# A change to a kernel

A Trainium2 kernel in raw Bass. Each change is traced through the code before it is run; then its result is given, and at the end why.

## The inputs

From the reference program:

~~~python
kernel_name = 'mk_conv_preact_d4_conv_nhwc96_e064d3'
~~~

The reference program's inputs, by name, type and shape:

~~~text
x: float32 [8, 64, 64, 96]
L0_conv_in_proj_w: float32 [384, 96]
L0_conv_conv_w: float32 [192, 1, 3, 3]
L0_conv_conv_b: float32 [192]
L0_conv_x_proj_w: float32 [4, 48, 192]
L0_conv_dt_proj_w: float32 [4, 192, 16]
L0_conv_dt_proj_b: float32 [4, 192]
L0_conv_A_logs: float32 [768, 16]
L0_conv_Ds: float32 [768]
L0_conv_ln_gamma: float32 [192]
L0_conv_ln_beta: float32 [192]
L0_conv_out_proj_w: float32 [96, 192]
L1_conv_in_proj_w: float32 [384, 96]
L1_conv_conv_w: float32 [192, 1, 3, 3]
L1_conv_conv_b: float32 [192]
L1_conv_x_proj_weight: float32 [4, 38, 192]
L1_conv_dt_projs_weight: float32 [4, 192, 6]
L1_conv_dt_projs_bias: float32 [4, 192]
L1_conv_A_logs: float32 [768, 16]
L1_conv_Ds: float32 [768]
L1_conv_out_norm_w: float32 [192]
L1_conv_out_norm_b: float32 [192]
L1_conv_out_proj_w: float32 [96, 192]
L2_conv_in_proj_w: float32 [384, 96]
L2_conv_conv_w: float32 [192, 1, 3, 3]
L2_conv_conv_b: float32 [192]
L2_conv_x_proj_w: float32 [4, 38, 192]
L2_conv_dt_projs_w: float32 [4, 192, 6]
L2_conv_dt_projs_b: float32 [4, 192]
L2_conv_A_logs: float32 [4, 192, 16]
L2_conv_Ds: float32 [4, 192]
L2_conv_ln_g: float32 [192]
L2_conv_ln_b: float32 [192]
L2_conv_out_proj_w: float32 [96, 192]
L3_conv_W_in: float32 [384, 96]
L3_conv_conv_w: float32 [192, 3]
L3_conv_conv_b: float32 [192]
L3_conv_W_x: float32 [38, 192]
L3_conv_W_dt: float32 [192, 6]
L3_conv_b_dt: float32 [192]
L3_conv_A_log: float32 [192, 16]
L3_conv_D: float32 [192]
L3_conv_W_out: float32 [96, 192]
~~~

## The kernel

This version passes the check below. Parts that the changes do not touch are left out, as marked.

~~~python
from contextlib import ExitStack
import numpy as np
import concourse.bass as bass
from concourse import mybir
F32 = mybir.dt.float32
BF16 = mybir.dt.bfloat16
ALU = mybir.AluOpType
ACT = mybir.ActivationFunctionType
P = 128
NBATCH, SIDE, DM = 8, 64, 96
L = SIDE * SIDE
DI = 2 * DM
NS = 16
RMAX = 16
PAIRS = NBATCH // 2
TILES = 3
BANK = 512
BANKS_L = L // BANK
ROWS_PER_BANK = BANK // SIDE
CH = 1024
HALVES = CH // BANK
NCH = L // CH
PAD = SIDE + 2
GN_EPS = LN_EPS = 1e-5
KINDS = ["cross", "snake", "cross", "causal"]
DIRS = {"cross": 4, "snake": 4, "causal": 1}
SEQS = {"cross": 2, "snake": 2, "causal": 1}
STEPS = TILES * NS
QUADS, GROUP = 4, 32
UNITS = STEPS // 2
TILE_UNITS = UNITS // TILES
PAIRS_OF_GROUPS = UNITS // QUADS
# ... lines 33 to 51 stand in the diff
        return [(slice(0, SIDE), natural[:, a:b, :])]
    lo, hi = SIDE - 1 - a, SIDE - 1 - b
    flipped = natural[:, lo:(hi if hi >= 0 else None):-1, 1::2]
    return [(slice(0, None, 2), natural[:, a:b, 0::2]), (slice(1, None, 2), flipped)]
def column_order(kind, image):
    if kind != "snake":
        return [(slice(0, SIDE), image.rearrange("p h w -> p w h"))]
    return [(slice(0, None, 2), image[:, 0::2, :].rearrange("p h w -> p w h")),
            (slice(1, None, 2), image[:, 1::2, ::-1].rearrange("p h w -> p w h"))]
def both_orders(kind, image, col):
    if kind != "snake":
        return [(col[:, :, :], image.rearrange("p h w -> p w h"))]
    E, O, down, odd = slice(0, None, 2), slice(1, None, 2), slice(SIDE - 1, None, -2), slice(SIDE - 2, None, -2)
    parts = [(E, E, E, E), (O, E, down, O), (O, O, O, odd), (E, O, odd, down)]
    return [(col[:, cw, ch], image[:, h, w].rearrange("p h w -> p w h")) for cw, ch, h, w in parts]
def stage_semaphores(nc, ctx, names):
    return {n: ctx.enter_context(nc.semaphore(n)) for n in names.split()}
# ... lines 69 to 72 left out
def to_channels_stage(nc, T, x_in, x_t):
    names = ("tokens_in0 tokens_in1 transposed copied tokens_used stored0 stored1")
    blocks = L // P
    BANKS = 4
    with ExitStack() as ctx:
        sem = stage_semaphores(nc, ctx, names)
        tokens = [ctx.enter_context(nc.sbuf_tensor(f"tokens{j}", [P, blocks, DM], F32)) for j in range(2)]
        chan = [ctx.enter_context(nc.sbuf_tensor(f"chan{j}", [DM, L], F32)) for j in range(2)]
        ps = ctx.enter_context(nc.psum_tensor("ps_t", [P, BANKS, BANK], F32))
        tokens_in, stored = [sem["tokens_in0"], sem["tokens_in1"]], [sem["stored0"], sem["stored1"]]
        with nc.Block() as block:
# ... lines 84 to 99 left out
            def _(pe):
                for b in range(NBATCH):
                    pe.wait_ge(tokens_in[b % 2], 16 * (b // 2 + 1))
                    for c in range(BANKS_L):
# ... lines 104 to 106 left out
                        for j in range(4):
                            mm = pe.transpose(ps[0:DM, n % BANKS, j * P:(j + 1) * P], tokens[b % 2][:, 4 * c + j, :],
                                              T["ident"][:, :])
                            if j == 3:
                                mm.then_inc(sem["transposed"], 1)
                    pe.wait_ge(sem["transposed"], (b + 1) * BANKS_L)
                    pe.sem_inc(sem["tokens_used"], 1)
# ... lines 114 to 124 left out
def setup_stage(nc, T, W, layers, neg_a):
    names = ("logs_in exp_done neg_done stored")
    with ExitStack() as ctx:
        sem = stage_semaphores(nc, ctx, names)
        cols = [DIRS[KINDS[n]] * TILES * NS for n in layers]
# ... lines 130 to 151 left out
def expand_stage(nc, kind, T, W, x_t, useq, zgate):
    K = SEQS[kind]
    causal = kind == "causal"
    TAPS = 3 if causal else 9
    PE_TAPS = 0 if causal else 2
# ... lines 157 to 165 left out
    with ExitStack() as ctx:
        sem = stage_semaphores(nc, ctx, names)
        def sb(name, shape, dt=F32):
            return ctx.enter_context(nc.sbuf_tensor(name + W["tag"], shape, dt))
# ... lines 170 to 180 left out
        ps = ctx.enter_context(nc.psum_tensor("ps_e" + W["tag"], [P, 3, BANK], F32))
        psg = ctx.enter_context(nc.psum_tensor("ps_g" + W["tag"], [P, BANK], F32))
        pst = ctx.enter_context(nc.psum_tensor("ps_t" + W["tag"], [P, 2, 2, BANK], F32))
# ... lines 184 to 202 left out
        with nc.Block() as block:
# ... lines 204 to 234 left out
            def _(pe):
# ... lines 236 to 243 left out
                def project(s, which, m, blocks=range(BANKS_L)):
# ... lines 245 to 248 left out
                    for c in blocks:
                        cols = slice(c * BANK, (c + 1) * BANK)
# ... lines 251 to 254 left out
                        bank = ps[:, (m + c) % 3, :]
                        if t != 1:
                            mm = pe.matmul(bank, win[:, o:o + P], xn[half][:, t // 2, cols], start=True, stop=True)
                        else:
                            for b in range(2):
                                mm = pe.matmul(bank[64 * b:64 * b + 64, :], win[:, o + P:o + DI],
                                               xn[half][:, b, cols], start=True, stop=True)
                        mm.then_inc(sem["ps_full"], 1)
                def add_taps(s, j):
# ... lines 264 to 270 left out
                    for a in range(2):
                        r = PIECE_ROWS * j + ROWS_PER_BANK * a
                        for n in range(PE_TAPS):
                            mm = pe.matmul(pst[:, j % 2, a, :], diag[:, t * PE_TAPS + n, :],
# ... lines 275 to 309 left out
            def _(act):
# ... lines 311 to 313 left out
                def normalise(p, half):
                    act.wait_ge(sem["scale_ready"], p + 1)
                    for b in range(2):
                        act.activation(xn[half][:, b, :], xn[half][:, b, :], ACT.Identity, bias=nbias[:, b:b + 1],
                                       scale=rstd[:, b:b + 1]).then_inc(sem["normed"], 1)
# ... lines 319 to 333 left out
                def take_gate(s, m):
                    n = turns.index(("gate", s))
                    slot_free(n)
                    dst = image(ready[n % 2])
# ... lines 338 to 399 left out
            def _(dve):
# ... lines 401 to 422 left out
                def invert(p):
# ... lines 424 to 426 left out
                    dve.scalar_tensor_tensor(out=nbias[:], in0=gmean[:], scalar=-1.0, in1=rstd[:], op0=ALU.mult,
                                             op1=ALU.mult).then_inc(sem["scale_ready"], 1)
                def weight(t, tap):
                    return convw[:, t * TAPS + tap:t * TAPS + tap + 1]
                def begin(s, j):
# ... lines 432 to 447 left out
                    dve.scalar_tensor_tensor(out=image(acc[s % TILES])[:, a:b, :], in0=tap_view(t, PE_TAPS, a, b),
                                             scalar=weight(t, PE_TAPS),
                                             in1=pst[:, j % 2].rearrange("p a (h w) -> p (a h) w", w=SIDE),
                                             op0=ALU.mult, op1=ALU.add).then_inc(sem["started"], 1)
# ... lines 452 to 493 left out
def scan_stage(nc, kind, T, W, useq, neg_a, yseq, bcdram, splitdram):
    K = DIRS[kind]
    both_ways = K > 1
    G = SEQS[kind] * PAIRS
    NC = K * PAIRS * NCH
    BODY_CHUNKS = 2
    BS = BODY_CHUNKS * STEPS
    BODY_TILES = BODY_CHUNKS * TILES
    H_START = 4
    BU = BODY_CHUNKS * UNITS
    BODY_PAIRS = BODY_CHUNKS * PAIRS_OF_GROUPS
    on_pool = [v for v in range(BU) if v % TILE_UNITS in POOL_UNITS]
    PB = len(on_pool)
# ... lines 507 to 514 stand in the diff
        return v // QUADS
    def batch_of(v):
        return v // BATCH_UNITS % 2
    def c_count(v):
        return 64 * (v // BATCH_UNITS + 1)
    def b_count(k):
        return 64 * (k // B_RING + 1)
    def delta_count(j):
        return 128 * (j // DELTA_RING + 1)
    def du_count(j):
        return 128 * (j // DU_RING + 1)
    C_BODY = 64 * 2 * BODY_CHUNKS
    B_BODY = 64 * PB // B_RING
    DELTA_BODY = 128 * BODY_PAIRS // DELTA_RING
    DU_BODY = 128 * BODY_PAIRS // DU_RING
# ... lines 530 to 535 left out
    with ExitStack() as ctx:
        sem = stage_semaphores(nc, ctx, names)
        def sb(name, shape, dt=F32):
            return ctx.enter_context(nc.sbuf_tensor(name + W["tag"], shape, dt))
        def ring(name, n, shape=(P, CH), dt=F32):
            return [sb(f"{name}{j}", list(shape), dt) for j in range(n)]
        pick = sb("pick", [96, 2 * QUADS, P], BF16)
        dd = ring("dd", 2, (P, TILES, P))
        u, wx, wdt = ring("u", 2, (P, TILES, CH)), ring("wx", 2, (P, TILES, 96)), ring("wdt", 2, (32, TILES, P))
        bdt, na, bc = ring("bdt", 2, (P, TILES)), ring("na", 2, (P, TILES * NS)), ring("bc", 2, (96, CH), BF16)
        flat = sb("flat", [P, FLAT])
        split = sb("split", [P, 3, FLAT], BF16)
        rows = sb("rows", [64, CH])
        dts = ring("dts", 2, (32, CH))
        relu, ex, log, excess = (sb(name, [P, CH]) for name in ("relu", "ex", "log", "excess"))
        delta, du, ybuf = sb("delta", [P, CH + 1]), sb("du", [P, CH]), sb("ybuf", [P, CH])
        delta4, du4 = ring("delta4_", DELTA_RING, (P, 2, CH)), ring("du4_", DU_RING, (P, 2, CH + 1))
        decay = ring("decay", DECAY_RING)
        h = ring("h", H_RING, (P, 2, CH + 1))
        c4, b4 = ring("c4_", QUADS), ring("b4_", B_RING)
        made = ring("made", MADE_RING, (P, 2, CH))
        c_in = [sem[f"c_in{j}"] for j in range(QUADS)]
        b_in = [sem[f"b_in{j}"] for j in range(B_RING)]
# ... lines 559 to 566 stand in the diff
        def backward(q):
            return both_ways and q % 2 == 1
        def chunk_and_direction(i, q):
            if not both_ways:
                return i * BODY_CHUNKS + q, (i * BODY_CHUNKS + q) // (PAIRS * NCH)
            if not backward(q):
                return i, i // (PAIRS * NCH)
            return (i // NCH) * NCH + ((i % NCH) * -1 + (NCH - 1)), i // (PAIRS * NCH) + SEQS[kind]
        with nc.Block() as block:
            @block.sync
            def _(sp):
                def load(i, q):
                    C, k = chunk_and_direction(i, q)
                    sp.dma_start(dd[q][:], W["dd"][k]).then_inc(sem["x_full"], 16)
                    sp.dma_start(u[q][:], useq[C].rearrange("t q l -> q t l")).then_inc(sem["x_full"], 16)
                    sp.dma_start(wx[q][:], W["wx"][k]).then_inc(sem["x_full"], 16)
                    sp.dma_start(wdt[q][:], W["wdt"][k]).then_inc(sem["x_full"], 16)
                    sp.dma_start(bdt[q][:], W["bdt"][k]).then_inc(sem["x_full"], 16)
                def load_decay(i, q):
                    sp.dma_start(na[q][:], neg_a[chunk_and_direction(i, q)[1]]).then_inc(sem["na_in"], 16)
                def store_rows(C, q):
                    sp.wait_ge(sem["rows_saved"], C * HALVES + HALVES)
                    sp.dma_start(bcdram[q], rows[:]).then_inc(sem["rows_stored"], 16)
# ... lines 590 to 593 left out
                def store_split(C):
                    sp.wait_ge(sem["split_lo"], C + 1)
                    sp.dma_start(splitdram.rearrange("c (p f) -> p c f", f=FLAT), split[:])\
                        .then_inc(sem["split_stored"], 16)
                def load_bc(C, q):
                    sp.wait_ge(sem["split_stored"], C * 16 + 16)
                    sp.dma_start(bc[q][:], splitdram.rearrange("c (r l) -> (c r) l", l=CH)).then_inc(sem["bc_in"], 16)
                def load_quad(dst, signal, v, base):
                    q = v // UNITS % BODY_CHUNKS
                    for j in range(QUADS):
                        row = base + NS * batch_of(v) + QUADS * (v % QUADS) + j
                        sp.dma_start(dst[GROUP * j:GROUP * j + GROUP, :],
                                     bcdram[q, row:row + 1, :].broadcast_to((GROUP, CH))).then_inc(signal, 16)
                def load_c(v):
                    load_quad(c4[v % QUADS], c_in[v % QUADS], v, 2 * NS)
                def load_b(k):
                    load_quad(b4[k % B_RING], b_in[k % B_RING], on_pool[k % PB] + BU * (k // PB), 0)
                def spread_pair(dst, signal, src, j, at=0):
                    first = 2 * GROUP * (j % 2)
                    for c in range(2):
                        for r in range(QUADS):
                            sp.dma_start(dst[GROUP * r:GROUP * r + GROUP, c, at:at + CH],
                                         src[first + GROUP * c:first + GROUP * c + GROUP, :])\
                                .then_inc(signal, 16)
                def spread_delta(j):
                    spread_pair(delta4[j % DELTA_RING], delta_in[j % DELTA_RING], delta[:, 1:], j)
                def spread_du(j):
                    spread_pair(du4[j % DU_RING], du_in[j % DU_RING], du, j, 1)
                def store_y(i, C0, T_):
                    q, t = T_ // TILES, T_ % TILES
                    sp.wait_ge(sem["y_copied"], C0 * TILES + (T_ + 2))
# ... lines 625 to 631 stand in the diff
                    if v >= BU:
                        return
                    n, T_ = v % TILE_UNITS, v // TILE_UNITS
# ... lines 635 to 644 stand in the diff
                    if n == DU_OUT_AT[1]:
                        spread_du(2 * T_ + 3)
                    if n == DELTA_OUT_AT[0]:
                        sp.wait_ge(sem["delta_ready"], C0 * TILES + (T_ + 2))
                        spread_delta(2 * T_ + 2)
                    if n == DELTA_OUT_AT[1]:
                        spread_delta(2 * T_ + 3)
                def chunk_work(i, C0, v):
                    q, n = v // UNITS, v % UNITS
                    Q = (q + 1) % BODY_CHUNKS
                    I = i if q + 1 < BODY_CHUNKS else (i + 1) % (NC // BODY_CHUNKS)
                    if n == LOAD_AT:
                        sp.wait_ge(sem["reduced"], C0 * UNITS + (q * UNITS + H_RING + REDUCE_LAG - (TILE_UNITS - 1 - SKIP_AT)))
# ... lines 658 to 669 left out
                sp.dma_start(pick[:], W["pick"].bitcast(BF16)).then_inc(sem["pick_in"], 16)
                store_rows(0, 0)
                load_flat(0, 0)
                sp.wait_ge(sem["delta_ready"], 1)
# ... lines 674 to 677 left out
                sp.wait_ge(sem["du_ready"], 1)
                for j in range(2):
                    spread_du(j)
                for k in range(B_RING):
                    load_b(k)
                store_split(0)
                load_bc(0, 0)
                for v in range(Y_STORE + 1):
                    after_gate(0, 0, v)
                with sp.Fori(0, NC // BODY_CHUNKS) as i:
                    C0 = i * BODY_CHUNKS
                    for v in range(Y_STORE + 1, BU + Y_STORE + 1):
# ... lines 690 to 696 stand in the diff
                    sp.wait_ge(sem[name], 16 * (NC + 1))
                bodies = NC // BODY_CHUNKS
                for g in range(QUADS):
                    sp.wait_ge(c_in[g], bodies * C_BODY + c_count(g))
                for k in range(B_RING):
                    sp.wait_ge(b_in[k], bodies * B_BODY + b_count(k))
                for j in range(2):
                    sp.wait_ge(delta_in[j], bodies * DELTA_BODY + delta_count(j))
                    sp.wait_ge(du_in[j], bodies * DU_BODY + du_count(j))
# ... lines 706 to 724 stand in the diff
                    if a == 0 and s == 0:
                        pe.wait_ge(sem["x_full"], C * 80 + 80)
                    mm = pe.matmul(psc[0:96, HALF[a]], wx[q][:, s, :], u[q][:, s, HALF[a]],
                                   start=(s == 0), stop=(s == TILES - 1))
                    if s == TILES - 1:
                        mm.then_inc(sem["proj_full"], 1)
                def project_delta(seen, q, t, a):
                    pe.wait_ge(sem["dts_ready"], seen * HALVES + (a + 1))
                    pe.wait_ge(sem["rows_saved"], seen * HALVES + (a + 1))
                    pe.matmul(psc[:, HALF[a]], wdt[q][:, t, :], dts[q][:, HALF[a]], start=True, stop=True)\
# ... lines 735 to 752 stand in the diff
                def remainder(C):
                    pe.wait_ge(sem["flat_in"], C * 16 + 16)
                    pe.wait_ge(sem["split_hi"], C + 1)
                    pe.matmul(psc[:, 0:FLAT], T["ident"][:, :], flat[:], start=True, stop=False, skip_group_check=True)
                    pe.matmul(psc[:, 0:FLAT], T["less_bf"][:, :], split[:, 0, :], start=False, stop=False,
                              skip_group_check=True).then_inc(sem["rest_ready"], 1)
                def less_mid(C):
                    pe.wait_ge(sem["split_mid"], C + 1)
                    pe.matmul(psc[:, 0:FLAT], T["less_bf"][:, :], split[:, 1, :], start=False, stop=True,
                              skip_group_check=True).then_inc(sem["lo_ready"], 1)
                def reduce(C0, v):
                    pe.wait_ge(sem["gated"], C0 * UNITS + (v + 1 + REDUCE_LAG))
                    if v % TILE_UNITS == 0:
                        pe.wait_ge(sem["y_copied"], C0 * TILES + (v // TILE_UNITS + 1))
# ... lines 767 to 780 stand in the diff
                pe.wait_ge(sem["zeroed"], H_RING)
                for cols in HALF:
                    mm = pe.matmul(psy[:, cols], T["ident"][:, :], h[0][:, 0, cols], start=True, stop=True)
                mm.then_inc(sem["reduced"], H_RING)
                for a in range(HALVES):
                    for s in range(TILES):
                        project_x(0, 0, a, s)
                for a in range(HALVES):
                    project_delta(0, 0, 0, a)
                for term in range(4):
                    for a in range(HALVES):
                        add_up(0, term, a)
                psc_free(0)
# ... lines 794 to 814 stand in the diff
                        for j, at in enumerate(XDBL_AT):
                            if (t, n) == at:
                                if j == 0:
                                    psc_free(C0 * TILES + after)
                                project_x(C0 + (q + 1), (q + 1) % BODY_CHUNKS, j // TILES, j % TILES)
                        if (t, n) == REST_AT:
                            psc_free(C0 * TILES + after)
                            remainder(C0 + (q + 1))
                        if (t, n) == LESS_MID_AT:
                            less_mid(C0 + (q + 1))
                        if s % 2 == 1:
                            reduce(C0, s // 2 - REDUCE_LAG)
                for v in range(REDUCE_LAG):
# ... lines 828 to 842 stand in the diff
                    dve.wait_ge(sem["decay_ready"], S + (s + 1))
                    v = s // 2
                    if s % 2 == 0:
                        dve.wait_ge(sem["reduced"], C0 * UNITS + (v + 1 + REDUCE_LAG))
                        dve.wait_ge(sem["state_saved"], C0 * UNITS + (v + 1))
                    if s == 0:
                        dve.wait_ge(sem["state_zeroed"], g + 1)
                    k = s % STEPS
                    order = slice(None, None, -1) if backward(q) else slice(None)
                    first = state[:, q if both_ways else 0, k:k + 1]
                    out = h[v % H_RING][:, s % 2, 1:]
                    if v in on_pool:
                        p = on_pool.index(v)
                        dve.wait_ge(sem["pool_multiplied"], body * PB + (p + 1))
                        dve.tensor_tensor_scan(out, slot[s % 2][:, order], made[p % MADE_RING][:, s % 2, order],
                                               first, ALU.mult, ALU.add).then_inc(sem["h_ready"], 1)
                    else:
                        dve.wait_ge(sem["b_multiplied"], body * by_vector(BS - 1) + by_vector(s))
                        dve.tensor_tensor_scan(out, decay[s % DECAY_RING][:, order], slot[s % 2][:, order],
                                               first, ALU.mult, ALU.add).then_inc(sem["h_ready"], 1)
                dve.sem_inc(sem["h_ready"], H_START)
# ... lines 864 to 876 stand in the diff
            def _(act):
                def decay_of(i, s):
                    i, s = i + s // BS, s % BS
                    q, t, n = place(s)
                    C = i * BODY_CHUNKS
                    S = C * STEPS + s
                    j = pair_of(s // 2)
                    if s % (2 * QUADS) == 0:
                        act.wait_ge(delta_in[j % DELTA_RING], i * DELTA_BODY + delta_count(j))
                    if t == 0 and n == 0:
                        act.wait_ge(sem["na_in"], C * 16 + 16 * (q + 1))
                    k = s % STEPS
                    if s // 2 in on_pool:
                        act.wait_ge(sem["h_ready"], S + (H_START - 1))
# ... lines 891 to 898 stand in the diff
                    act.wait_ge(sem["h_ready"], C0 * STEPS + (2 * v + 2 + H_START))
                    q = v // UNITS
                    act.copy(state[:, q if both_ways else 0, k:k + 2], h[v % H_RING][:, :, CH])\
                        .then_inc(sem["state_saved"], 1)
                def copy_projected(C, q, a, count):
                    act.wait_ge(sem["proj_full"], count)
                    act.wait_ge(sem["rows_stored"], C * 16)
                    act.copy(rows[:, HALF[a]], psc[0:64, HALF[a]]).then_inc(sem["rows_saved"], 1)
                    act.copy(dts[q][:, HALF[a]], psc[64:96, HALF[a]]).then_inc(sem["dts_ready"], 1)
                def parts(A, q, t, count):
                    act.wait_ge(sem["proj_full"], count)
                    bias = bdt[q][:, t:t + 1]
                    act.activation(relu[:], psc[:], ACT.Relu, bias=bias).then_inc(sem["relu_ready"], 1)
                    act.activation(ex[:], psc[:], ACT.Abs, bias=bias).then_inc(sem["abs_ready"], 1)
                def exponential(A):
                    act.wait_ge(sem["abs_ready"], A + 1)
                    act.activation(ex[:], ex[:], ACT.Exp, scale=-1.0).then_inc(sem["exp_ready"], 1)
                    act.wait_ge(sem["exp_ready"], A + 1)
                    act.activation(excess[:], ex[:], ACT.Identity, bias=1.0)\
                        .then_inc(sem["one_plus_ready"], 1)
                def logarithm(A):
                    act.wait_ge(sem["exp_ready"], A + 1)
                    act.activation(log[:], ex[:], ACT.Ln, bias=1.0).then_inc(sem["log_ready"], 1)
                def correction(A):
                    act.wait_ge(sem["one_plus_ready"], A + 1)
                    act.activation(excess[:], excess[:], ACT.Identity, bias=1.0, scale=-1.0)\
                        .then_inc(sem["excess_ready"], 1)
# ... lines 926 to 932 stand in the diff
                def first_part(C):
                    act.wait_ge(sem["flat_in"], C * 16 + 16)
                    act.wait_ge(sem["split_stored"], C * 16)
                    act.copy(split[:, 0, :], flat[:]).then_inc(sem["split_hi"], 1)
                def second_part(C):
                    act.wait_ge(sem["rest_ready"], C + 1)
                    act.copy(split[:, 1, :], psc[:, 0:FLAT]).then_inc(sem["split_mid"], 1)
                def last_part(C):
                    act.wait_ge(sem["lo_ready"], C + 1)
# ... lines 942 to 952 stand in the diff
                    act.copy(rows[:, HALF[a]], psc[0:64, HALF[a]]).then_inc(sem["rows_saved"], 1)
                    act.copy(dts[0][:, HALF[a]], psc[64:96, HALF[a]]).then_inc(sem["dts_ready"], 1)
                parts(0, 0, 0, 2 * HALVES)
                exponential(0)
                logarithm(0)
                correction(0)
                take_delta(0, 0)
                act.wait_ge(sem["flat_in"], 16)
                act.copy(split[:, 0, :], flat[:]).then_inc(sem["split_hi"], 1)
                second_part(0)
                last_part(0)
                for s in range(AHEAD):
                    decay_of(0, s)
                per_g = (2 if both_ways else 1) * NCH // BODY_CHUNKS
                with act.Fori(0, G) as g:
                    act.wait_ge(sem["h_ready"], g * (per_g * BS) + H_START)
                    act.wait_ge(sem["state_saved"], g * (per_g * BU) + H_RING)
                    act.copy(state[:].rearrange("p a k -> p (a k)"), T["zeros"][:, :]).then_inc(sem["state_zeroed"], 1)
                    with act.Fori(0, per_g) as half:
                        i = g * per_g + half
                        C0 = i * BODY_CHUNKS
                        for s in range(BS):
                            q, t, n = place(s)
                            after = s // NS + 1
# ... lines 977 to 988 left out
                            if n == PARTS_AT:
                                count = base + 2 * HALVES + (HALVES if t == 0 else HALVES * (t + 2))
# ... lines 991 to 1005 left out
                            if late:
                                decay_of(i, s + AHEAD)
                        save(C0, BU - 1)
                copy_y(NC, 0, BODY_CHUNKS - 1)
            @block.gpsimd
            def _(pool):
                def gate(C0, body, v):
                    pool.wait_ge(sem["h_ready"], C0 * STEPS + (2 * v + 2 + H_START))
                    g = v % QUADS
                    if v % BATCH_UNITS < QUADS:
                        pool.wait_ge(c_in[g], body * C_BODY + c_count(v))
                    both = h[v % H_RING]
                    order = slice(None, None, -1) if backward(v // UNITS) else slice(None)
# ... lines 1019 to 1032 stand in the diff
                    pool.wait_ge(b_in[k % B_RING], i * B_BODY + b_count(k))
                    pool.wait_ge(du_in[j % DU_RING], i * DU_BODY + du_count(j))
                    pool.tensor_tensor(made[k % MADE_RING][:], du4[j % DU_RING][:, :, 1:],
# ... lines 1036 to 1047 stand in the diff
        clear(nc, sem)
def merge_stage(nc, kind, T, W, useq, yseq, zgate, x_t, out, last):
    K = DIRS[kind]
    norm = kind != "causal"
    assert not (last and norm)
    names = ("w_in job_in0 job_in1 job_in2 job_in3 paired total_step x_in x_free gate_in0 gate_in1 "
             "centred_full squared copied var_full rooted inverted spread normed affine gated "
             "out_full out_stored x_done x_stored taken turned job_in4 job_in5 job_in6 job_in7 block_in0 block_in1")
    NB = BANKS_L
    DEPTH = 4
    jobs = [(w, t, c) for t in range(TILES) for w in (("row", "col") if K > 1 else ("row",)) for c in range(NCH)]
# ... lines 1059 to 1071 left out
    with ExitStack() as ctx:
        sem = stage_semaphores(nc, ctx, names)
# ... lines 1074 to 1077 left out
        def sb(name, shape, dt=F32):
            return ctx.enter_context(nc.sbuf_tensor(name + W["tag"], shape, dt))
# ... lines 1080 to 1095 left out
        cent = ctx.enter_context(nc.psum_tensor("cent" + W["tag"], [P, TILES, BANK], F32))
        scale = ctx.enter_context(nc.psum_tensor("scale" + W["tag"], [P, TILES, BANK], F32))
        outp = ctx.enter_context(nc.psum_tensor("outp" + W["tag"], [P, 2, BANK], F32))
# ... lines 1099 to 1113 left out
        with nc.Block() as block:
            @block.sync
            def _(sp):
                def load_job(pair, count, j):
                    w, t, c = jobs[j]
                    s = j % DEPTH
                    if last:
                        to = count % 2
                        if j == 0 and count:
                            sp.wait_ge(sem["gated"], (count - 1) * NB + 2)
                        sp.dma_start(total[to][:, t, c * CH:(c + 1) * CH], y_v[0, pair, c, t]).then_inc(y_in[to][c], 16)
# ... lines 1125 to 1129 left out
                    first = 0 if w == "row" else 1
# ... lines 1131 to 1178 left out
            def _(pe):
                def centre(p, c, half):
# ... lines 1181 to 1183 left out
                    for d in range(TILES):
                        for n, s in enumerate(MATES[d]):
                            mm = pe.matmul(cent[:, d, :], centre_by[:, s, d, :],
# ... lines 1187 to 1189 left out
                def variance(p, c):
                    pe.wait_ge(sem["squared"], p * NB + (c + 1))
                    pe.wait_ge(sem["normed"], p * NB + (c + 1))
                    for s in range(TILES):
                        mm = pe.matmul(scale[0:96, 0, :], average_by[:, s, :], sq[:, s, :], start=(s == 0),
                                       stop=(s == TILES - 1))
                    mm.then_inc(sem["var_full"], 1)
                def spread(p, c):
                    pe.wait_ge(sem["inverted"], p * NB + (c + 1))
                    for s in range(TILES):
                        rows = slice(32 * s, 32 * s + 2)
                        mm = pe.matmul(scale[:, s, :], spread_by[rows, :], root[rows, :], start=True, stop=True)
                    mm.then_inc(sem["spread"], 1)
                def project(p, c):
# ... lines 1204 to 1211 left out
                    if not last:
# ... lines 1213 to 1215 left out
                        for b in range(2):
                            rows = slice(64 * b, 64 * b + 64)
                            mm = pe.matmul(outp[0:DM, b, :], wo[rows, DM:2 * DM], g[rows, 1, :],
                                           start=False, stop=True)
                    else:
# ... lines 1221 to 1223 left out
                        for b in range(2):
                            rows = slice(64 * b, 64 * b + 64)
                            pe.matmul(outs[c % 2][0:DM, b, :], wo[rows, DM:2 * DM], g[rows, 1, :],
                                      start=False, stop=False)
                        for b in range(2):
                            mm = pe.matmul(outs[c % 2][0:DM, b, :], T["ident"][0:DM, 0:DM],
                                           xb[c % 2][:, b, :], start=False, stop=True)
                    mm.then_inc(sem["out_full"], 1)
                def turn(p, c):
                    pe.wait_ge(sem["taken"], p * NB + (c + 3))
                    pe.wait_ge(sem["x_done"], p * NB + (c + 1))
                    for b in range(2):
                        for j in range(4):
                            mm = pe.transpose(cent[:, b, j * DM:(j + 1) * DM], oc[c % 2][:, b, j * P:(j + 1) * P],
# ... lines 1238 to 1266 left out
            def _(act):
# ... lines 1268 to 1279 left out
                def gain(p, c):
                    act.wait_ge(sem["normed"], p * NB + (c + 2))
                    for t in range(TILES):
                        act.activation(tn[c % 2][:, t, :], tn[c % 2][:, t, :], ACT.Identity, bias=lnb[:, t:t + 1],
                                       scale=lng[:, t:t + 1]).then_inc(sem["affine"], 1)
# ... lines 1285 to 1319 left out
            def _(dve):
                def add_job(count, j):
# ... lines 1322 to 1328 left out
                    if w == "row":
# ... lines 1330 to 1334 left out
                        here = acc[:, c * CH:(c + 1) * CH]
# ... lines 1336 to 1403 left out
def build(nc, args, out, layers=(0, 1, 2, 3)):
    names = ("win", "convw", "convb", "wx", "wdt", "bdt", "a_log", "dd", "lng", "lnb", "wo")
    shared = {k: args[k] for k in ("pick", "centre", "average", "spread")}
    W = {n: {"tag": f"_{n}", **shared, **{k: args[f"{k}{n}"] for k in names}} for n in layers}
# ... lines 1408 to 1410 left out
    yseq = nc.dram_tensor("yseq", [chunks, TILES, P, CH], F32, kind="Internal").ap()
# ... lines 1412 to 1416 left out
    with ExitStack() as ctx:
        T = {}
        for name, shape, dt in (("ident", [P, P], F32), ("group", [DM, DM], F32),
                                ("eps", [P, 1], F32), ("zeros", [P, 2 * TILES * NS], F32),
                                ("less_bf", [P, P], BF16), ("fold", [P, GROUP], F32)):
            T[name] = ctx.enter_context(nc.sbuf_tensor(f"t_{name}", shape, dt))
        loaded = ctx.enter_context(nc.semaphore("tables_in"))
        filled = ctx.enter_context(nc.semaphore("tables_filled"))
# ... lines 1425 to 1439 left out
        for n in layers:
            kind = KINDS[n]
            count = SEQS[kind] * PAIRS * NCH
# ... lines 1443 to 1448 left out
def by_quads(a):
    K = a.shape[0]
    a = a.reshape(K, 2, 2, GROUP, TILES, QUADS, QUADS)
    return a.transpose(6, 3, 0, 4, 1, 5, 2).reshape(P, K * STEPS)
def constants():
# ... lines 1454 to 1459 left out
    pick = np.zeros((3, 2, NS, 2, QUADS, QUADS, GROUP), np.uint16)
# ... lines 1461 to 1469 left out
    return {
        "ident": np.eye(P, dtype=np.float32),
        "pick": pick.reshape(96, 2 * QUADS, P),
        "fold": np.tile(np.eye(GROUP, dtype=np.float32), (QUADS, 1)),
# ... lines 1474 to 1478 left out
def layer_arrays(n, w):
    K = DIRS[KINDS[n]]
# ... lines 1481 to 1484 left out
    for b in range(2):
        rows = slice(64 * b, 64 * b + 64)
# ... lines 1487 to 1528 left out
def kernel(**inputs):
# ... lines 1530 to 1533 left out
    args = {k: nc.dram_tensor(f"in_{k}", a.shape, mybir.dt.from_np(a.dtype), kind="ExternalInput").ap()
# ... lines 1535 to 1539 left out
~~~

## The check

Each version is built for the chip and then run in the instruction-level simulator with its race detector on. The run must end, and the outputs must be finite and agree with the reference within bounds. A version can fail by a data race, a semaphore race, a deadlock, NaN or inf, wrong values, a read of memory that it has not written, or a refusal by the build. The simulator fills memory that was never written with NaN and refuses most reads of bytes that still belong to an earlier tile.

## Change 1, to the kernel above

~~~diff
--- before.py
+++ after.py
@@ -33,19 +33,19 @@
 BATCH_UNITS = UNITS // 2
 POOL_UNITS, POOL_LEAD = (2, 5, 7), 2
 H_RING, DECAY_RING, DELTA_RING, DU_RING, B_RING, MADE_RING = 4, 3, 3, 2, 2, 2
-AHEAD, REDUCE_LAG = 2, 2
+AHEAD, FILL_LAG, REDUCE_LAG = 2, 2, 2
 FLAT = 2 * NS * CH // P
-DELTA_AT = (0, 1)
+DELTA_AT = (1, 1)
 PARTS_AT, EXP_AT, LOG_AT, CORRECTION_AT, TAKE_AT = 2, 3, 4, 5, 8
-SUM_AT = (4, 4, 5, 5, 6, 6, 7, 7)
+SUM_AT = (3, 3, 5, 5, 5, 5, 7, 7)
 COPY_Y_AT = 4
-XDBL_AT = [(0, 10), (0, 10), (0, 11), (0, 12), (0, 13), (0, 14)]
-SAVE_AT = [(0, 12), (0, 15)]
-HI_AT, REST_AT, MID_AT, LESS_MID_AT, LO_AT = (1, 9), (1, 10), (1, 11), (1, 12), (1, 13)
-DU_AT, Y_STORE = 4, 1
+XDBL_AT = [(0, 11), (0, 11), (0, 11), (0, 13), (0, 13), (0, 13)]
+SAVE_AT = [(0, 12), (0, 14)]
+HI_AT, REST_AT, MID_AT, LESS_MID_AT, LO_AT = (1, 10), (1, 11), (1, 12), (1, 13), (1, 14)
+DU_AT, Y_STORE = 5, 1
 SKIP_AT = 5
-DELTA_OUT_AT, DU_OUT_AT = (3, 4), (4, 7)
-LOAD_AT, ROWS_STORE_AT, FLAT_AT, SPLIT_STORE_AT, BC_AT = 2, 6, 8, 13, 15
+DELTA_OUT_AT, DU_OUT_AT = (3, 6), (4, 7)
+LOAD_AT, ROWS_STORE_AT, FLAT_AT, SPLIT_STORE_AT, BC_AT = 2, 8, 10, 16, 18
 def first_order(kind, natural, rows=(0, SIDE)):
     a, b = rows
     if kind != "snake":
@@ -507,8 +507,6 @@
     assert PB % B_RING == 0 and PB % MADE_RING == 0 and BU % H_RING == 0 and BODY_PAIRS % DELTA_RING == 0 and BODY_PAIRS % DU_RING == 0
     def place(s):
         return s // STEPS, s // NS % TILES, s % NS
-    def filled(v):
-        return v + 1 - sum(w <= v for w in on_pool)
     def by_vector(s):
         return s + 1 - sum((2 * v <= s) + (2 * v + 1 <= s) for v in on_pool)
     def pair_of(v):
@@ -559,8 +557,7 @@
         delta_in = [sem[f"delta_in{j}"] for j in range(DELTA_RING)]
         du_in = [sem[f"du_in{j}"] for j in range(DU_RING)]
         state = sb("state", [P, 2, TILES * NS])
-        slots = ctx.enter_context(nc.psum_tensor("slots" + W["tag"], [P, 2, CH], F32))
-        slot = [slots[:, j, :] for j in range(2)]
+        slot = [ctx.enter_context(nc.psum_tensor(f"slot{j}" + W["tag"], [P, CH], F32)) for j in range(2)]
         psc = ctx.enter_context(nc.psum_tensor("psc" + W["tag"], [P, CH], F32))
         psy = ctx.enter_context(nc.psum_tensor("psy" + W["tag"], [P, CH], F32))
         HALF = [slice(a * BANK, (a + 1) * BANK) for a in range(HALVES)]
@@ -625,7 +622,11 @@
                     here = chunk_and_direction(i, q)[0]
                     if backward(q):
                         here = here + SEQS[kind] * PAIRS * NCH
-                    sp.dma_start(yseq[here, t], ybuf[:]).then_inc(sem["y_stored"], 16)
+                    halves = yseq[here, t].rearrange("(r p) (a f) -> a p r f", r=2, a=HALVES)
+                    for a in range(HALVES):
+                        sp.dma_start(halves[HALVES - 1 - a if backward(q) else a],
+                                     ybuf[2 * GROUP * a:2 * GROUP * a + 2 * GROUP, :].rearrange("p (r f) -> p r f", r=2))\
+                            .then_inc(sem["y_stored"], 16)
                 def after_gate(i, C0, v):
                     if v % TILE_UNITS == Y_STORE and v >= TILE_UNITS:
                         store_y(i, C0, v // TILE_UNITS - 1)
@@ -635,10 +636,10 @@
                     new_c, new_b = v % BATCH_UNITS >= BATCH_UNITS - QUADS, v in on_pool
                     if new_c or new_b or n == DU_OUT_AT[1]:
                         sp.wait_ge(sem["gated"], C0 * UNITS + (v + 1 + REDUCE_LAG))
+                    if new_b:
+                        load_b(on_pool.index(v) + B_RING)
                     if new_c:
                         load_c(v + QUADS)
-                    if new_b:
-                        load_b(on_pool.index(v) + B_RING)
                     if n == DU_OUT_AT[0]:
                         sp.wait_ge(sem["du_ready"], C0 * TILES + (T_ + 2))
                         spread_du(2 * T_ + 2)
@@ -690,7 +691,7 @@
                         after_gate(i, C0, v)
                         if v < BU:
                             chunk_work(i, C0, v)
-                sp.wait_ge(sem["y_stored"], 16 * (NC * TILES + 2))
+                sp.wait_ge(sem["y_stored"], 32 * (NC * TILES + 2))
                 sp.wait_ge(sem["x_full"], 80 * (NC + 1))
                 sp.wait_ge(sem["na_in"], 16 * (NC + 1))
                 for name in ("rows_stored", "flat_in", "split_stored", "bc_in"):
@@ -706,19 +707,19 @@
                 sp.wait_ge(delta_in[2], bodies * DELTA_BODY)
             @block.tensor
             def _(pe):
-                def fill_b(C0, v, first=False):
-                    body, v = v // BU, v % BU
-                    q = v // UNITS
-                    if v in on_pool:
+                def fill_b(C0, s, first=False):
+                    body, s = s // BS, s % BS
+                    q, t, n = place(s)
+                    if s // 2 in on_pool:
                         return
-                    S = (C0 + body * BODY_CHUNKS) * STEPS + 2 * v
-                    if v % UNITS == 0:
+                    S = (C0 + body * BODY_CHUNKS) * STEPS + s
+                    if t == 0 and n == 0:
                         pe.wait_ge(sem["bc_in"], (C0 + body * BODY_CHUNKS) * 16 + 16 * (q + 1))
                     if not first:
                         pe.wait_ge(sem["h_ready"], S + (H_START - 1))
-                    rows_of = batch_of(v) * QUADS + v % QUADS
+                    rows_of = batch_of(s // 2) * QUADS + s // 2 % QUADS
                     for cols in HALF:
-                        mm = pe.matmul(slot[0][:, cols], pick[:, rows_of, :], bc[q % 2][:, cols],
+                        mm = pe.matmul(slot[s % 2][:, cols], pick[:, rows_of, :], bc[q % 2][:, cols],
                                        start=True, stop=True)
                     mm.then_inc(sem["b_full"], 1)
                 def project_x(C, q, a, s):
@@ -735,18 +736,19 @@
                         .then_inc(sem["proj_full"], 1)
                 def psc_free(A):
                     pe.wait_ge(sem["delta_ready"], A + 1)
+                    pe.wait_ge(sem["du_ready"], A + 1)
                 def add_up(A, term, a):
                     if term == 0 and a == 0:
                         pe.wait_ge(sem["relu_ready"], A + 1)
                         pe.wait_ge(sem["abs_ready"], A + 1)
                     if term == 1 and a == 0:
+                        pe.wait_ge(sem["exp_ready"], A + 1)
+                    if term == 2 and a == 0:
                         pe.wait_ge(sem["log_ready"], A + 1)
-                    if term == 2 and a == 0:
+                    if term == 3 and a == 0:
                         pe.wait_ge(sem["excess_ready"], A + 1)
-                    if term == 3 and a == 0:
-                        pe.wait_ge(sem["exp_ready"], A + 1)
                     mm = pe.matmul(psc[:, HALF[a]], T["ident"][:, :],
-                                   (relu, log, excess, ex)[term][:, HALF[a]], start=(term == 0), stop=(term == 3),
+                                   (relu, ex, log, excess)[term][:, HALF[a]], start=(term == 0), stop=(term == 3),
                                    skip_group_check=True)
                     if term == 3 and a == HALVES - 1:
                         mm.then_inc(sem["summed"], 1)
@@ -767,14 +769,16 @@
                     if v % TILE_UNITS == SKIP_AT:
                         q, t = v // UNITS % BODY_CHUNKS, v // TILE_UNITS % TILES
                         order = slice(None, None, -1) if backward(q) else slice(None)
-                        for cols in HALF:
-                            pe.matmul(psy[:, cols], dd[q][:, t, :], u[q][:, t, order][:, cols], start=False, stop=False,
-                                      skip_group_check=True)
-                    first = 2 * GROUP * (pair_of(v) % 2)
-                    for cols in HALF:
+                        for r in range(2):
+                            chans = slice(2 * GROUP * r, 2 * GROUP * r + 2 * GROUP)
+                            for a, cols in enumerate(HALF):
+                                pe.matmul(psy[2 * GROUP * a:2 * GROUP * a + 2 * GROUP, HALF[r]], dd[q][:, t, chans],
+                                          u[q][:, t, order][:, cols], start=False, stop=False, skip_group_check=True)
+                    bank = HALF[pair_of(v) % 2]
+                    for a, cols in enumerate(HALF):
                         for c in range(2):
-                            rows = slice(first + GROUP * c, first + GROUP * c + GROUP)
-                            mm = pe.matmul(psy[rows, cols], T["fold"][:, :], h[v % H_RING][:, c, cols],
+                            rows = slice(2 * GROUP * a + GROUP * c, 2 * GROUP * a + GROUP * c + GROUP)
+                            mm = pe.matmul(psy[rows, bank], T["fold"][:, :], h[v % H_RING][:, c, cols],
                                            start=(v % QUADS == 0), stop=(v % QUADS == QUADS - 1),
                                            skip_group_check=True)
                     mm.then_inc(sem["reduced"], 1)
@@ -794,21 +798,23 @@
                 remainder(0)
                 less_mid(0)
                 pe.wait_ge(sem["pick_in"], 16)
-                fill_b(0, 0, first=True)
+                for s in range(FILL_LAG):
+                    fill_b(0, s, first=True)
                 with pe.Fori(0, NC // BODY_CHUNKS) as i:
                     C0 = i * BODY_CHUNKS
                     for s in range(BS):
-                        if s % 2 == 0:
-                            fill_b(C0, s // 2 + 1)
+                        if s % 2 == 1:
+                            fill_b(C0, s - 1 + FILL_LAG)
+                            fill_b(C0, s + FILL_LAG)
                         q, t, n = place(s)
                         after = s // NS + 1
-                        if n in DELTA_AT:
-                            a = DELTA_AT.index(n)
-                            if a == 0 and t == 0:
-                                psc_free(C0 * TILES + s // NS)
-                            if a == 0 and t == 2:
-                                pe.wait_ge(sem["split_lo"], C0 + (q + 2))
-                            project_delta(C0 + (q + (t > 0)), after // TILES % BODY_CHUNKS, after % TILES, a)
+                        for a, at in enumerate(DELTA_AT):
+                            if n == at:
+                                if a == 0 and t == 0:
+                                    psc_free(C0 * TILES + s // NS)
+                                if a == 0 and t == 2:
+                                    pe.wait_ge(sem["split_lo"], C0 + (q + 2))
+                                project_delta(C0 + (q + (t > 0)), after // TILES % BODY_CHUNKS, after % TILES, a)
                         for j, at in enumerate(SUM_AT):
                             if n == at:
                                 add_up(C0 * TILES + after, j // HALVES, j % HALVES)
@@ -828,15 +834,23 @@
                     reduce(NC, v - REDUCE_LAG)
             @block.vector
             def _(dve):
-                def multiply(C0, body, v):
-                    dve.wait_ge(sem["b_full"], body * filled(BU - 1) + filled(v))
-                    dve.wait_ge(sem["h_ready"], C0 * STEPS + (2 * v + H_START))
-                    j = pair_of(v)
-                    if v % QUADS == 0 or v % QUADS == 1 and v - 1 in on_pool:
+                def delta_u(i, T_):
+                    q, t = T_ // TILES % BODY_CHUNKS, T_ % TILES
+                    dve.wait_ge(sem["delta_ready"], i * BODY_TILES + (T_ + 1))
+                    dve.wait_ge(sem["x_full"], i * (80 * BODY_CHUNKS) + 80 * (T_ // TILES + 1))
+                    if T_:
+                        for j in (2 * T_ - 2, 2 * T_ - 1):
+                            dve.wait_ge(du_in[j % DU_RING], i * DU_BODY + du_count(j))
+                    dve.tensor_tensor(du[:], psc[:], u[q][:, t, :], ALU.mult).then_inc(sem["du_ready"], 1)
+                def multiply(C0, body, s):
+                    q, t, n = place(s)
+                    count = by_vector(s)
+                    dve.wait_ge(sem["b_full"], body * by_vector(BS - 1) + count)
+                    j = pair_of(s // 2)
+                    if s // 2 % QUADS == 0 or s // 2 % QUADS == 1 and s // 2 - 1 in on_pool and s % 2 == 0:
                         dve.wait_ge(du_in[j % DU_RING], body * DU_BODY + du_count(j))
-                    dve.tensor_tensor(slots[:, ::-1, :], du4[j % DU_RING][:, ::-1, 1:],
-                                      slots[:, 0:1, :].broadcast_to((P, 2, CH)), ALU.mult)\
-                        .then_inc(sem["b_multiplied"], 2)
+                    dve.tensor_tensor(slot[s % 2][:], du4[j % DU_RING][:, s % 2, 1:], slot[s % 2][:], ALU.mult)\
+                        .then_inc(sem["b_multiplied"], 1)
                 def scan(C0, body, s, g):
                     q, t, n = place(s)
                     S = C0 * STEPS
@@ -864,13 +878,17 @@
                 for j in range(H_RING):
                     dve.memset(h[j][:], 0.0).then_inc(sem["zeroed"], 1)
                 per_g = (2 if both_ways else 1) * NCH // BODY_CHUNKS
+                delta_u(0, 0)
                 with dve.Fori(0, G) as g:
                     with dve.Fori(0, per_g) as half:
                         body = g * per_g + half
                         C0 = body * BODY_CHUNKS
                         for v in range(BU):
+                            if v % TILE_UNITS == DU_AT:
+                                delta_u(body, v // TILE_UNITS + 1)
                             if v not in on_pool:
-                                multiply(C0, body, v)
+                                multiply(C0, body, 2 * v)
+                                multiply(C0, body, 2 * v + 1)
                             scan(C0, body, 2 * v, g)
                             scan(C0, body, 2 * v + 1, g)
             @block.scalar
@@ -891,8 +909,8 @@
                         dst = slot[s % 2]
                     else:
                         act.wait_ge(sem["h_ready"], S + (H_START - DECAY_RING + 1))
-                        dst = decay[s % DECAY_RING][:]
-                    act.activation(dst, delta4[j % DELTA_RING][:, s % 2, :], ACT.Exp, scale=na[q][:, k:k + 1])\
+                        dst = decay[s % DECAY_RING]
+                    act.activation(dst[:], delta4[j % DELTA_RING][:, s % 2, :], ACT.Exp, scale=na[q][:, k:k + 1])\
                         .then_inc(sem["decay_ready"], 1)
                 def save(C0, v):
                     k = 2 * (v % UNITS)
@@ -926,7 +944,6 @@
                 def take_delta(A, T_, i=None):
                     act.wait_ge(sem["summed"], A + 1)
                     if i is not None:
-                        act.wait_ge(sem["du_ready"], A)
                         for j in (2 * T_ - 2, 2 * T_ - 1):
                             act.wait_ge(delta_in[j % DELTA_RING], i * DELTA_BODY + delta_count(j))
                     act.copy(delta[:, 1:], psc[:]).then_inc(sem["delta_ready"], 1)
@@ -942,11 +959,12 @@
                     act.copy(split[:, 2, :], psc[:, 0:FLAT]).then_inc(sem["split_lo"], 1)
                 def copy_y(C0, T_, q):
                     act.wait_ge(sem["reduced"], C0 * UNITS + (T_ * TILE_UNITS + H_RING + REDUCE_LAG))
-                    act.wait_ge(sem["y_stored"], C0 * (16 * TILES) + 16 * (T_ + 1))
+                    act.wait_ge(sem["y_stored"], C0 * (32 * TILES) + 32 * (T_ + 1))
                     order = slice(None, None, -1) if backward(q) else slice(None)
-                    act.copy(ybuf[:], psy[:, order]).then_inc(sem["y_copied"], 1)
+                    act.copy(ybuf[:].rearrange("p (r f) -> p r f", r=2),
+                             psy[:].rearrange("p (r f) -> p r f", r=2)[:, :, order]).then_inc(sem["y_copied"], 1)
                 act.sem_inc(sem["state_saved"], H_RING)
-                act.sem_inc(sem["y_stored"], 32)
+                act.sem_inc(sem["y_stored"], 64)
                 act.preload_act_table_set("natural_log_exp_and_others")
                 for a in range(HALVES):
                     act.wait_ge(sem["proj_full"], a + 1)
@@ -1019,14 +1037,6 @@
                     pool.tensor_tensor(both[:, :, 0:CH], both[:, :, 1:],
                                        c4[g][:, order].unsqueeze(1).broadcast_to((P, 2, CH)), ALU.mult)\
                         .then_inc(sem["gated"], 1)
-                def delta_u(i, T_):
-                    q, t = T_ // TILES % BODY_CHUNKS, T_ % TILES
-                    pool.wait_ge(sem["delta_ready"], i * BODY_TILES + (T_ + 1))
-                    pool.wait_ge(sem["x_full"], i * (80 * BODY_CHUNKS) + 80 * (T_ // TILES + 1))
-                    if T_:
-                        for j in (2 * T_ - 2, 2 * T_ - 1):
-                            pool.wait_ge(du_in[j % DU_RING], i * DU_BODY + du_count(j))
-                    pool.tensor_tensor(du[:], delta[:, 1:], u[q][:, t, :], ALU.mult).then_inc(sem["du_ready"], 1)
                 def multiply(i, v):
                     k = on_pool.index(v % BU) + PB * (v // BU)
                     j = pair_of(v)
@@ -1036,12 +1046,9 @@
                                        b4[k % B_RING][:].unsqueeze(1).broadcast_to((P, 2, CH)), ALU.mult)\
                         .then_inc(sem["pool_multiplied"], 1)
                 pool.sem_inc(sem["gated"], REDUCE_LAG)
-                delta_u(0, 0)
                 with pool.Fori(0, NC // BODY_CHUNKS) as i:
                     C0 = i * BODY_CHUNKS
                     for v in range(BU):
-                        if v % TILE_UNITS == DU_AT:
-                            delta_u(i, v // TILE_UNITS + 1)
                         if v + POOL_LEAD in on_pool:
                             multiply(i, v + POOL_LEAD)
                         gate(C0, i, v)
~~~

### Trace

1. Hunks in order.
 - Constants: `FILL_LAG`, and moved slots `DELTA_AT`, `SUM_AT`, `XDBL_AT`, `SAVE_AT`, `HI_AT`..`LO_AT`, `DU_AT`, `DELTA_OUT_AT`, `ROWS_STORE_AT`..`BC_AT`.
 - `filled` removed.
 - `slots` [P,2,CH] becomes two PSUM tensors `slot[0]`, `slot[1]`.
 - `store_y`: two DMAs per tile, `y_stored` +32.
 - `after_gate`: `load_b` placed before `load_c`; final `y_stored` wait 32×.
 - `fill_b` per step s, into `slot[s % 2]`.
 - `psc_free` also waits on `du_ready`; `add_up` order becomes relu, ex, log, excess.
 - `reduce`: new psy layout.
 - PE loop: two fills on odd s; the `DELTA_AT` loop.
 - Vector: `delta_u` added, reading `psc`; `multiply` per step.
 - Scalar: `dst[:]`, `take_delta` loses its `du_ready` wait, `copy_y` reorders, priming is 64.
 - Pool: `delta_u` removed.

2. PSUM space. `slot0`, `slot1`, `psc` and `psy` are CH=1024 fp32 = 4 KiB = 2 banks each, 8 banks in all, the same as with `slots`. This closes.

3. fill_b. The prologue fills s=0,1. At odd s=1 it fills s=2 and s=3; at s=95 the calls are 96+2-2... in numbers, s=BS-1=95 gives fills 96 and 97, so body 1, s=0,1. Each waits `h_ready >= S + H_START - 1` = S+3, where `dve.sem_inc(sem["h_ready"], H_START)` primes 4. S+3 therefore means S-1 scans are complete, indices 0..S-2. Slot S%2 was last used by step S-2, whose scan is index S-2. Fill 2 needs scan 0, fill 3 needs scan 1. Both uses of a slot (B·du, or decay for pool units) end at that scan. The slot is free at the fill, so this closes.

4. Can fill order deadlock? On PE at s=1, fill 3 waits for scan 1, and then the rest of s=1 runs, including `reduce(C0, s//2 - REDUCE_LAG)` = reduce(-2). Scan of step 4 (v=2) needs `reduced >= v+1+REDUCE_LAG` = 5; priming is H_RING=4, so reduced counts 4 plus the reductions from index -2 on. Reductions -2,-1 and 0 come at s=1,3,5. Scan at v needs v+3-4 = v-1 reductions, so v=2 needs reduce(-2), made at s=1 after fill 3. Scan 1 (v=0) needs none. At odd s=2m+1 PE waits for scan 2m+1 (v=m), which needs m-1 reductions; m were made earlier. No cycle arises there.

5. Does reduce(m-2) wait on something later? It waits `gated >= (m-2)+1+2` with REDUCE_LAG=2 primed, so gate m-2, whose scans are before 2m+1. This closes.

6. multiply. The old body waited `h_ready >= 2v+H_START` because the multiply wrote both slots, one of which the fill had not guarded. Now each step has its own fill, guarded in step 3. `b_full` count: by_vector(s) counts vector steps through s, one fill increment each. `b_multiplied` is +1 each and the scan waits by_vector(s). These agree. Multiply reads and writes `slot[s%2]` in place with one PSUM tensor input and du4 in SBUF, which the Trainium skill allows (at most one tensor input from PSUM). du_in waits: unit v%4==0 at both steps, or v%4==1 after a pool unit at the first step. Pool units with v%12 in (2,5,7) never fall on v%4==0, since 2,5,7 mod 4 are 2,1,3, so the wait is always met.

7. Decay for pool units: `dst = slot[s % 2]` behind `h_ready >= S+3`, as for the fill. For a pool unit the vector engine fills neither slot. This closes. `dst[:]` now slices a tensor handle: `slot[j]` is a psum tensor and `decay[j]` an sbuf tensor, so both work. In scan, `slot[s % 2][:, order]` indexes a handle, legal.

8. delta_u on Vector reads `psc[:]`, u and writes `du`. It waits `delta_ready >= T_+1`, so take_delta's copy out of psc is complete. psc then holds the softplus sum for the tile until the next PE write. For the first call, PE after the prologue `psc_free(0)` now waits `du_ready >= 1` before `remainder(0)`. Does DVE reach delta_u(0,0)? It runs right after the memsets, and needs `x_full >= 80`. The sync queue issues load(0,0) early (lines left out), and `sp.wait_ge(sem["du_ready"], 1)` follows. No cycle shows.

9. Steady state: which writes to psc follow take_delta? TAKE_AT=8 within tile t fills delta for tile t+1; DU_AT=5 is in units, so delta_u(T+1) sits at v%12... TILE_UNITS is UNITS/TILES: STEPS=48, UNITS=24, TILE_UNITS=8. (Step 6's modulus of 12 is corrected to 8: 2,5,7 mod 4 are again 2,1,3, so the result stands.) Unit 5 is steps 10, 11. project_x starts at n=11, t=0 behind `psc_free(C0*TILES + after)`, i.e. `du_ready >= after+1`. remainder at (1,11) has psc_free too. For t=2, project_delta at n=1 of the next q's t=0 calls psc_free(s//NS), and for t=1, n=1 it follows project_x with `rows_saved`/`dts_ready` waits. For t=2 it waits `split_lo`. All writers are guarded.

10. Does psc_free at PE n=11 deadlock with delta_u at vector unit 5? PE at s=11 first fills 12 and 13, which waits scan 11 (v=5); delta_u comes before scans 10, 11 on Vector, needing delta_ready from Scalar's TAKE_AT=8. Take needs `summed`, from add_up at n=7 on PE. Before that PE needs the fills at n=7, scan 7. Scalar's actions at 8 follow decay_of(s+2) issued near; decay for step 10 needs scan 10-3=7. No cycle. DELTA_AT n=1 and PARTS_AT=2, EXP 3, LOG 4, CORRECTION 5: add_up at n=3 needs relu, abs, then at n=5 exp, log, at n=7 excess. At PE n=3 the terms at 3 are (j=0,1) relu; n=5 is j=2..5 ex, log; all precede. Scalar at n=4 issues decay 6 needing scan 3 or so; PE at n=5 has already filled 7. Closes.

11. The `ex` term: correction and exponential. Next `parts` writes `ex` and `excess` after proj_full, following PE's previous sums (PE order, matmuls complete in order). Scalar's in-place waits keep. Sum relu + ex... the old order contained the same four terms, so the order only alters rounding.

12. delta_u and `du`: rewritten after `du_in` waits for pairs 2T-2, 2T-1. Removed in take_delta: `du_ready >= A`, which guarded delta against Pool reading it; du now reads psc. delta's spread is waited by delta_in. psc being written by parts' predecessor is guarded in step 9. u[q] reload: LOAD_AT waits `reduced` at a position counted in reductions through SKIP_AT. delta_u is another reader of u[q]; its last use for q is T=2 at unit 5 of tile 1, earlier than the skip reduction of tile 2 by gate and scan order on the same Vector queue. The semaphore `reduced` follows scans after delta_u, so this orders.

13. reduce layout. Rows 64a+32c, bank HALF[pair%2]. Old psy had pair in rows, time-half in bank. `start=(v % 4 == 0)` clears bank × quadrants; the pair r occupies its own bank, so pair 1's start leaves pair 0 alone. Which units follow? Pair 0 is v%8 0..3, pair 1 is 4..7. Skip at v%8==5 writes both banks with start=False: bank 0's group has finished with bits set, so it adds; bank 1 was started at v=4, adds. Both are complete before the tile's end. Skip lhsT `dd[:, t, chans]` is [128,64], out 64 rows, rhs 512: legal. 32-row output at partition 96 existed before.

14. copy_y: psy viewed as [p, r, f]; backward reverses f within each r. ybuf[64a+p', r, f] holds channel 64r+p', scan half a. store: `yseq "(r p) (a f) -> a p r f"` gives channel r*64+p, half a. For backward, h is stored in scan order (out is not reversed, inputs are), so scan half a is time half 1-a, reversed inside: matches `HALVES-1-a`. Forward matches. ybuf's partition dim 0 is sliced 64 rows; the DRAM side is [64,2,512] against [64,2,512]. Legal.

15. y_stored: +32 per tile, primed 64, final 32*(NC*3+2), copy_y waits `C0*96 + 32*(T_+1)`. The first copy, T_=0 of body 0, passes. Old: 16·(T_+1) with 32 primed, at T_ needing T_-1 stores; same ratio. Is a partial sum possible? With two DMAs per tile, a value is full only when all prior stores have landed, because store T_ is issued only after copy T_. Stored count before copy T is at most 64+32·T, and the first copy is T_=-1 in a body, wanting 32·T_+32. At copy T_ (BODY index), stores issued through T_-1 counting the dummy... the old ratios carry the same equality, so full landing is required.

16. Moved slots: XDBL at n=11, `SAVE_AT` (0,12) and (0,14): half 0's three products at n=11, half 1 at n=13; saves follow each. ROWS_STORE_AT=8 and FLAT 10 units: sync at unit 8 waits rows_saved made at t=0 step 14 (unit 7). HI (1,10) = step 26 on Scalar, flat at unit 10 = step 20. LO (1,14) = step 30, SPLIT_STORE 16, BC 18. bc[Q] is needed at fill s=48, issued at 47, unit 23. The order holds. In `after_gate` the wait right ahead of `load_c` is on the gate count, and `load_b` before `load_c` shares that wait.

17. `DELTA_OUT_AT` (3,6): delta_ready at step 8-9, unit 4; sync's unit is gate-delayed by Y_STORE nothing visible. delta_u(T+1) waits du_in for pairs 2T and 2T+1, whose spreads are issued at units 4 and 7 of the previous tile; the latter waits gate 7 of that tile. Decay of tile T+1 step 0 needs delta4 pair 2T+2, spread at unit 3; pair 2T+3 reuses ring slot of pair 2T, at unit 6. That spread overwrites delta4 slot of pair 2T, read by decay steps 0..7 of tile T; sync at n=4 waits `du_ready`, which delta_u issues at unit 5 after scans of units 0..4, so decays 0..9 are done. Ordered.

18. `du4` ring 2: pair 2T+2 overwrites pair 2T at n=4 behind du_ready(T+2), issued on Vector after unit 4's multiplies; Vector is past pair 2T (units 0..3) and Pool's made for unit 2 precedes scan 4. At n=7 the `gated` wait covers pair 2T+1. Pool multiply for unit 7 precedes its gate. Both close.

19. No fault is found. The riskiest new access is the Vector read of `psc` in delta_u, closed by `pe.wait_ge(sem["du_ready"], A + 1)` in `psc_free`. Some scheduling lines are left out, which leaves a modest risk of ordering or deadlock. The forecast is a pass.

Verdict before the run: it passes the check (chance of passing: 77 in 100).

### Result

The version passed the check. It also gave the right result on a Trainium2 chip.

## Why change 1 passed

A near version failed with a data race:

~~~text
PsumBankConflict: PSUM bank conflict (core 0): DVE READ(psc_0) and the earlier Activation READ(psc_0) both use PSUM bank 4, partitions 0-31, and nothing orders them: the earlier instruction is Activation instruction #307 and engine DVE is only synchronized with Activation instructions through #306.
Prior Instruction I-5301 : ACT TensorCopy wait:S[summed]>=1 out=[dt.float32@delta_0_set+1:[[1025, 128], [1, 1024]]] in=[dt.float32@psc_0_set:[[1024, 128], [1, 1024]]]  update:S[delta_ready]++1
[cut]
~~~

From that version to this one:

~~~diff
--- before.py
+++ after.py
@@ -837,5 +837,5 @@
                 def delta_u(i, T_):
                     q, t = T_ // TILES % BODY_CHUNKS, T_ % TILES
-                    dve.wait_ge(sem["summed"], i * BODY_TILES + (T_ + 1))
+                    dve.wait_ge(sem["delta_ready"], i * BODY_TILES + (T_ + 1))
                     dve.wait_ge(sem["x_full"], i * (80 * BODY_CHUNKS) + 80 * (T_ // TILES + 1))
                     if T_:
~~~

The exposed access is the moved `delta_u`. Vector now reads `psc[:]`, which Scalar's `take_delta` also reads in `act.copy(delta[:, 1:], psc[:]).then_inc(sem["delta_ready"], 1)`. Both follow the same `summed` increment, so data alone does not separate two reads.

The rule comes from the Trainium skill's PSUM page: two engines may not touch one bank × quadrant at once, reads against reads included, and the hardware does not arbitrate.

`dve.wait_ge(sem["delta_ready"], i * BODY_TILES + (T_ + 1))` keeps it right, because that increment is attached to the copy itself. The near version waited on `summed` in that line. Its message names DVE READ(psc_0) against Activation READ(psc_0), bank 4, partitions 0-31, with DVE synchronized only through #306 while the copy is #307. The prior instruction printed, I-5301, waits on `summed` and updates `delta_ready`, so it is the Scalar half.

The other side is closed by `pe.wait_ge(sem["du_ready"], A + 1)` in `psc_free`: PE cannot refill `psc` before Vector has read it. The `du_ready` wait removed from `take_delta` protected `delta` from Pool's read, which no longer exists. The passing version was right on the chip; the near version on a chip is not run, though the page predicts a collision error and wrong reads.

The trace in hindsight. The forecast was right. Step 8 decided it: the `delta_ready` wait puts Vector's read after Scalar's copy; it did not state the read-read bank rule. Steps 9 and 19 closed the refill side.

Step 10 is false in "decay for step 10 needs scan 10-3=7". Step 10 is in unit 5, a pool unit, so `decay_of` waits `S + (H_START - 1)`, which is scan 8. Scan 8 still comes before `delta_u` on Vector, so no cycle follows.

Step 11 is false: "`parts` writes `ex` and `excess`". `parts` writes `relu` and `ex`; `exponential` writes `excess`.

Step 15 argues from too weak a fact: "store T_ is issued only after copy T_" is true but not tight. `store_y` waits for T_+2 copies, so it follows call T_+1. Its "at most 64+32·T", too loose to force full landing, becomes from T=1 on 64+32·(T−1) = 32·(T+1), exactly what `copy_y` waits for. The body's copy calls stand in left-out lines, so its "first copy is T_=-1" was a guess, and a wrong one: the first call is T_=0. Step 6's modulus 12 was corrected to 8 in step 9.

The result settles the deadlock doubt.

To carry over. When an elementwise read moves from an SBUF copy to the PSUM bank itself, check that it waits on the completion of any other engine's read of that bank, not merely on the producer, and that the next writer waits for the new reader.
